# Reordering of the expert-placement steps in the vector engine's software pipeline of the routing stage (loop body and tail)

A Trainium2 kernel in raw Bass, reviewed for correctness before it was run.

## The reference

~~~python
import numpy as np
import jax
import jax.numpy as jnp
def _softmax(x, axis=-1):
    return jax.nn.softmax(x, axis=axis)
def _gelu(x):
    return jax.nn.gelu(x, approximate=True)
def _silu(x):
    return jax.nn.silu(x)
def _sigmoid(x):
    return jax.nn.sigmoid(x)
def _layernorm(x, axis=-1, eps=1e-05):
    m = jnp.mean(x, axis=axis, keepdims=True)
    v = jnp.var(x, axis=axis, keepdims=True)
    return (x - m) / jnp.sqrt(v + eps)
def _scatter_add(tgt, idx, src, axis=0):
    return tgt.at[idx].add(src)
def _segment_sum(src, seg, n):
    return jax.ops.segment_sum(src, seg, n)
kernel_name = 'mk_gnn_ffn_d2_gnn_r8_456778'
def setup_inputs(seed: int=0):
    np.random.seed(seed)
    _w = jnp.asarray
    def _rec_inputs():
        import jax
        import jax.numpy as jnp
        _gk = jax.random.key(seed)
        x = -0.0003713 + 1 * jax.random.normal(jax.random.fold_in(_gk, 1), (12500, 256), jnp.float32)
        _s = jax.random.randint(jax.random.fold_in(_gk, 2), (100000,), 0, 12500, jnp.int32)
        _d = jax.random.randint(jax.random.fold_in(_gk, 3), (100000,), 0, 12500, jnp.int32)
        _loop = jnp.arange(12500, dtype=jnp.int32)
        src = jnp.concatenate([_s, _d, _loop])
        dst = jnp.concatenate([_d, _s, _loop])
        _o = jnp.argsort(dst, stable=True)
        src = src[_o]
        dst = dst[_o]
        edge_type_8 = jax.random.randint(jax.random.fold_in(_gk, 13), (212500,), 0, 8, jnp.int32)
        edge_weight = jax.random.uniform(jax.random.fold_in(_gk, 14), (212500,), jnp.float32, 0.0, 1)
        return (x, src, dst, edge_type_8, edge_weight)
    x, src, dst, edge_type_8, edge_weight = _rec_inputs()
    def _L0_gnn_setup():
        import jax, jax.numpy as jnp
        import numpy as np
        N_NODES = 6250
        N_EDGES = 100000
        IN_FEAT = 256
        OUT_FEAT = 256
        NUM_RELS = 8
        NUM_BASES = 8
        SUBMAT_IN = IN_FEAT // NUM_BASES
        SUBMAT_OUT = OUT_FEAT // NUM_BASES
        key = jax.random.key(seed)
        k_h, k_w, k_src, k_dst, k_rel, k_norm = jax.random.split(key, 6)
        h = jax.random.normal(k_h, (N_NODES, IN_FEAT), dtype=jnp.float32)
        weight = jax.random.normal(k_w, (NUM_RELS, NUM_BASES * SUBMAT_IN * SUBMAT_OUT), dtype=jnp.float32) * 0.05
        edge_src = jax.random.randint(k_src, (N_EDGES,), 0, N_NODES, dtype=jnp.int32)
        edge_dst = jax.random.randint(k_dst, (N_EDGES,), 0, N_NODES, dtype=jnp.int32)
        edge_rel = jax.random.randint(k_rel, (N_EDGES,), 0, NUM_RELS, dtype=jnp.int32)
        edge_norm = jax.random.uniform(k_norm, (N_EDGES,), dtype=jnp.float32)
        return {'h': h, 'weight': weight, 'edge_src': edge_src, 'edge_dst': edge_dst, 'edge_rel': edge_rel, 'edge_norm': edge_norm}
    _L0_gnn_all = _L0_gnn_setup()
    _L0_gnn_in = {k: v for k, v in _L0_gnn_all.items() if k in ('weight',)}
    del _L0_gnn_all
    def _L0_ffn_setup():
        import jax, jax.numpy as jnp
        import numpy as np
        B, S, D = (8, 512, 256)
        H = 4 * D
        CAPACITY = 0.5
        key = jax.random.key(seed)
        ks = jax.random.split(key, 6)
        x = jax.random.normal(ks[0], (B, S, D), dtype=jnp.float32)
        attention_mask = jnp.zeros((B, 1, 1, S), dtype=jnp.float32)
        wr = jax.random.normal(ks[1], (D, 1), dtype=jnp.float32) * 0.02
        br = jnp.zeros((1,), dtype=jnp.float32)
        w1 = jax.random.normal(ks[2], (D, H), dtype=jnp.float32) * 0.02
        b1 = jnp.zeros((H,), dtype=jnp.float32)
        w2 = jax.random.normal(ks[3], (H, D), dtype=jnp.float32) * 0.02
        b2 = jnp.zeros((D,), dtype=jnp.float32)
        return {'x': x, 'attention_mask': attention_mask, 'wr': wr, 'br': br, 'w1': w1, 'b1': b1, 'w2': w2, 'b2': b2}
    _L0_ffn_all = _L0_ffn_setup()
    _L0_ffn_in = {k: v for k, v in _L0_ffn_all.items() if k in ('attention_mask', 'wr', 'br', 'w1', 'b1', 'w2', 'b2')}
    del _L0_ffn_all
    def _L1_gnn_setup():
        import jax, jax.numpy as jnp
        import numpy as np
        N = 12500
        E = 200000
        IN = 256
        H = 4
        C = 64
        key = jax.random.key(seed)
        k1, k2, k3, k4, k5, k6 = jax.random.split(key, 6)
        x = jax.random.normal(k1, (N, IN), dtype=jnp.float32)
        edge_index = jax.random.randint(k2, (2, E), 0, N, dtype=jnp.int64)
        W = jax.random.normal(k3, (IN, H * C), dtype=jnp.float32) * (1.0 / np.sqrt(IN))
        att_src = jax.random.normal(k4, (H, C), dtype=jnp.float32) * 0.1
        att_dst = jax.random.normal(k5, (H, C), dtype=jnp.float32) * 0.1
        bias = jax.random.normal(k6, (H * C,), dtype=jnp.float32) * 0.01
        return {'x': x, 'edge_index': edge_index, 'W': W, 'att_src': att_src, 'att_dst': att_dst, 'bias': bias}
    _L1_gnn_all = _L1_gnn_setup()
    _L1_gnn_in = {k: v for k, v in _L1_gnn_all.items() if k in ('W', 'att_src', 'att_dst', 'bias')}
    del _L1_gnn_all
    def _L1_ffn_setup():
        import jax, jax.numpy as jnp
        import numpy as np
        B, S, D, E, H, K = (4, 512, 256, 8, 512, 2)
        key = jax.random.key(seed)
        ks = jax.random.split(key, 6)
        x = jax.random.normal(ks[0], (B, S, D), jnp.float32)
        Wg = jax.random.normal(ks[1], (D, E), jnp.float32) * 0.02
        bg = jnp.zeros((E,), jnp.float32)
        W1 = jax.random.normal(ks[2], (E, D, H), jnp.float32) * 0.02
        b1 = jnp.zeros((E, H), jnp.float32)
        W2 = jax.random.normal(ks[3], (E, H, D), jnp.float32) * 0.02
        b2 = jnp.zeros((E, D), jnp.float32)
        return {'x': x, 'Wg': Wg, 'bg': bg, 'W1': W1, 'b1': b1, 'W2': W2, 'b2': b2}
    _L1_ffn_all = _L1_ffn_setup()
    _L1_ffn_in = {k: v for k, v in _L1_ffn_all.items() if k in ('Wg', 'bg', 'W1', 'b1', 'W2', 'b2')}
    del _L1_ffn_all
    return {'x': x, 'src': src, 'dst': dst, 'edge_type_8': edge_type_8, 'edge_weight': edge_weight, 'L0_gnn_weight': _L0_gnn_in['weight'], 'L0_ffn_attention_mask': _L0_ffn_in['attention_mask'], 'L0_ffn_wr': _L0_ffn_in['wr'], 'L0_ffn_br': _L0_ffn_in['br'], 'L0_ffn_w1': _L0_ffn_in['w1'], 'L0_ffn_b1': _L0_ffn_in['b1'], 'L0_ffn_w2': _L0_ffn_in['w2'], 'L0_ffn_b2': _L0_ffn_in['b2'], 'L1_gnn_W': _L1_gnn_in['W'], 'L1_gnn_att_src': _L1_gnn_in['att_src'], 'L1_gnn_att_dst': _L1_gnn_in['att_dst'], 'L1_gnn_bias': _L1_gnn_in['bias'], 'L1_ffn_Wg': _L1_ffn_in['Wg'], 'L1_ffn_bg': _L1_ffn_in['bg'], 'L1_ffn_W1': _L1_ffn_in['W1'], 'L1_ffn_b1': _L1_ffn_in['b1'], 'L1_ffn_W2': _L1_ffn_in['W2'], 'L1_ffn_b2': _L1_ffn_in['b2']}
def reference(x, src, dst, edge_type_8, edge_weight, L0_gnn_weight, L0_ffn_attention_mask, L0_ffn_wr, L0_ffn_br, L0_ffn_w1, L0_ffn_b1, L0_ffn_w2, L0_ffn_b2, L1_gnn_W, L1_gnn_att_src, L1_gnn_att_dst, L1_gnn_bias, L1_ffn_Wg, L1_ffn_bg, L1_ffn_W1, L1_ffn_b1, L1_ffn_W2, L1_ffn_b2):
    import jax
    import jax.numpy as jnp
    def _L0_gnn_ref(h, weight, edge_src, edge_dst, edge_rel, edge_norm):
        import jax, jax.numpy as jnp
        import numpy as np
        N_NODES = 6250
        N_EDGES = 100000
        IN_FEAT = 256
        OUT_FEAT = 256
        NUM_RELS = 8
        NUM_BASES = 8
        SUBMAT_IN = IN_FEAT // NUM_BASES
        SUBMAT_OUT = OUT_FEAT // NUM_BASES
        N, in_feat = h.shape
        R = weight.shape[0]
        msg = h[edge_src] * edge_norm[:, None]
        seg = edge_rel * N + edge_dst
        agg = jax.ops.segment_sum(msg, seg, num_segments=R * N)
        agg = agg.reshape(R, N, NUM_BASES, SUBMAT_IN)
        W = weight.reshape(R, NUM_BASES, SUBMAT_IN, SUBMAT_OUT)
        out = jnp.einsum('rnbi,rbio->nbo', agg, W)
        return out.reshape(N, NUM_BASES * SUBMAT_OUT)
    def _L0_ffn_ref(x, attention_mask, wr, br, w1, b1, w2, b2):
        import jax, jax.numpy as jnp
        import numpy as np
        B, S, D = (8, 512, 256)
        H = 4 * D
        CAPACITY = 0.5
        b, s, d = x.shape
        weights = (jnp.einsum('bsd,do->bso', x, wr) + br)[..., 0]
        k = max(1, int(CAPACITY * s))
        kk = k - 1 if k > 1 else 1
        _, idx = jax.lax.top_k(weights, k)
        sel_idx = idx[:, :kk]
        sel = jnp.take_along_axis(x, sel_idx[:, :, None], axis=1)
        h = jax.nn.gelu(jnp.einsum('bkd,dh->bkh', sel, w1) + b1)
        y = jnp.einsum('bkh,hd->bkd', h, w2) + b2
        w_sel = jnp.take_along_axis(weights, sel_idx, axis=1)
        y = y * w_sel[..., None]
        batch_idx = jnp.arange(b)[:, None]
        processed = jnp.zeros_like(x).at[batch_idx, sel_idx].set(y)
        return processed + x
    def _L1_gnn_ref(x, edge_index, W, att_src, att_dst, bias):
        import jax, jax.numpy as jnp
        import numpy as np
        N = 12500
        E = 200000
        IN = 256
        H = 4
        C = 64
        n = x.shape[0]
        loops = jnp.arange(n, dtype=edge_index.dtype)
        src = jnp.concatenate([edge_index[0], loops])
        dst = jnp.concatenate([edge_index[1], loops])
        xp = (x @ W).reshape(n, H, C)
        a_src = jnp.einsum('nhc,hc->nh', xp, att_src)
        a_dst = jnp.einsum('nhc,hc->nh', xp, att_dst)
        alpha = jax.nn.leaky_relu(a_src[src] + a_dst[dst], negative_slope=0.2)
        amax = jax.ops.segment_max(alpha, dst, num_segments=n)
        amax = jnp.where(jnp.isfinite(amax), amax, 0.0)
        ex = jnp.exp(alpha - amax[dst])
        denom = jax.ops.segment_sum(ex, dst, num_segments=n)
        w = ex / denom[dst]
        msg = xp[src] * w[..., None]
        agg = jax.ops.segment_sum(msg, dst, num_segments=n)
        out = agg.reshape(n, H * C) + bias
        return jax.nn.elu(out)
    def _L1_ffn_ref(x, Wg, bg, W1, b1, W2, b2):
        import jax, jax.numpy as jnp
        import numpy as np
        B, S, D, E, H, K = (4, 512, 256, 8, 512, 2)
        Bv, Sv, Dv = x.shape
        gate_scores = x @ Wg + bg
        _, idx = jax.lax.top_k(gate_scores, K)
        mask = jax.nn.one_hot(idx, E, dtype=x.dtype).sum(axis=-2)
        xf = x.reshape(-1, Dv)
        mf = mask.reshape(-1, E)
        h = jax.nn.gelu(jnp.einsum('td,edh->teh', xf, W1) + b1[None], approximate=False)
        y = jnp.einsum('teh,ehd->ted', h, W2) + b2[None]
        out = jnp.einsum('ted,te->td', y, mf)
        return out.reshape(Bv, Sv, Dv)
    edge_index = jnp.stack([src, dst])
    x = x + _L0_gnn_ref(_layernorm(x, axis=-1), L0_gnn_weight, src, dst, edge_type_8, edge_weight)
    x = x + _L0_ffn_ref(_layernorm(x, axis=-1)[None], L0_ffn_attention_mask, L0_ffn_wr, L0_ffn_br, L0_ffn_w1, L0_ffn_b1, L0_ffn_w2, L0_ffn_b2)[0]
    x = x + _L1_gnn_ref(_layernorm(x, axis=-1), edge_index, L1_gnn_W, L1_gnn_att_src, L1_gnn_att_dst, L1_gnn_bias)
    x = x + _L1_ffn_ref(_layernorm(x, axis=-1)[None], L1_ffn_Wg, L1_ffn_bg, L1_ffn_W1, L1_ffn_b1, L1_ffn_W2, L1_ffn_b2)[0]
    return x
_drawn_inputs = setup_inputs
def setup_inputs(seed=0):
    import zlib
    import numpy as np
    out = dict(_drawn_inputs(seed))
    spreads = {'L0_ffn_b1': (0.0, 0.8),
     'L0_ffn_b2': (0.0, 0.646),
     'L1_ffn_bg': (0.0, 0.1),
     'L1_ffn_b1': (0.0, 0.491),
     'L1_ffn_b2': (0.0, 0.1)}
    factors = {'L0_ffn_wr': 3.734,
     'L0_ffn_w1': 4.25,
     'L0_ffn_w2': 3.976,
     'L1_gnn_bias': 8.0,
     'L1_gnn_att_dst': 3.38}
    for name, (base, spread) in spreads.items():
        noise = np.random.default_rng([zlib.crc32(name.encode()), seed]).standard_normal(out[name].shape)
        drawn = base * np.exp(spread * noise) if base else spread * noise
        out[name] = jnp.asarray(drawn.astype(out[name].dtype))
    for name, factor in factors.items():
        out[name] = (out[name] * factor).astype(out[name].dtype)
    return out
~~~

## The kernel before

This version passed the check below.

Parts that the change does not touch are left out, as marked.

~~~python
from contextlib import ExitStack
import concourse.bass as bass
from concourse import mybir
F32 = mybir.dt.float32
I32 = mybir.dt.int32
ALU = mybir.AluOpType
ACT = mybir.ActivationFunctionType
AX = mybir.AxisListType
ds = bass.ds
P = 128
N = 12500
E = 212500
D = 256
HALVES = D // P
R = 8
NB, SB = 8, 32
H0 = 1024
KEEP = 12500 // 2 - 1
HEADS, CH = 4, 64
X, H1 = 8, 512
NT = -(-N // P)
NP = NT * P
ROW = -(-(-(-E // P)) // P) * P
CHUNKS = ROW
SPAN = 2
WIDE = SPAN * P
SPANS = CHUNKS // SPAN
ACC = NP + WIDE
KR = ROW // P
EPS = 1e-5
BIG = 1e30
U = 16
GRP = 4
ITER = CHUNKS // U
SELS = 4
PICKS = 8
PAIRS = NT // 2
CAP = NP + P
TILES = 2 * NT + X
RING = 7
# ... lines 41 to 49 left out
def wait_past(eng, semaphore, n):
    if not isinstance(n, int) or n > 0:
        eng.wait_ge(semaphore, n)
def gnn_kernel(nc, a, out):
    ctx = ExitStack()
    def dram(name, shape, dt=F32):
        return nc.dram_tensor(name, shape, dt, kind="Internal").ap()
# ... lines 57 to 65 left out
    with ctx:
        in_use = []
        def sem(name):
            in_use.append(nc.alloc_semaphore(name=name))
# ... lines 70 to 74 left out
        def at(stack, name, shape, dt=F32):
            return stack.enter_context(nc.sbuf_tensor(name, shape, dt))
        def bank(stack, name, *shape, banks=1):
            t = stack.enter_context(nc.psum_tensor(name, [P, 512 * banks], F32))
# ... lines 79 to 81 left out
            view = t[:, 0:size]
            return view.rearrange("p (a b) -> p a b", a=shape[0]) if len(shape) == 2 else view
        ident = at(ctx, "ident", [P, P])
        iota_i = at(ctx, "iota_i", [P, WIDE], I32)
# ... lines 86 to 108 left out
        with ExitStack() as st:
# ... lines 110 to 128 left out
            with nc.Block() as block:
# ... lines 130 to 190 left out
                def _(pe):
# ... lines 192 to 196 left out
                    def step(t, i, b, left):
                        pe.wait_ge(hT_ready, t + 1)
                        for k in range(HALVES):
# ... lines 200 to 202 left out
                            for c in range(R * P // 512):
                                mm = pe.matmul(psO[k][:, c * 512:(c + 1) * 512], hT[:, b, k, :],
                                               rel_w[:, k, c * 512:(c + 1) * 512], start=True, stop=True)
                            mm.then_inc(product[k], 1)
                    pe.wait_ge(w_in, 16)
# ... lines 208 to 210 left out
        def aggregate(name, table, sums, index, local, first, scale, per_head):
            with ExitStack() as st:
                rows = at(st, f"{name}_rows", [P, U, D])
                staged = at(st, f"{name}_staged", [P, U], I32)
                pick = at(st, f"{name}_pick", [P, PICKS, WIDE])
                apart = at(st, f"{name}_apart", [P, PICKS, WIDE]) if per_head else None
                scaled = at(st, f"{name}_scaled", [P, PICKS, D]) if per_head else None
                part = [bank(st, f"{name}_part{k}", HALVES, 512, banks=HALVES)[:, :, 0:WIDE] for k in range(SELS)]
                idx_taken, idx_ready, idx_seen = sem(f"{name}_idx_taken"), sem(f"{name}_idx_ready"), sem(f"{name}_idx_seen")
# ... lines 220 to 222 left out
                product, added, cleared = sem(f"{name}_product"), sem(f"{name}_added"), sem(f"{name}_cleared")
                rows_used, used_from = (rows_scaled, 0) if per_head else (product, 1)
                GROUPS = U // GRP
                with nc.Block() as block:
                    @block.scalar
                    def _(act):
                        def matrices(n, half, first_pass=False):
                            if not first_pass:
                                act.wait_ge(product, n * GRP - GRP + 1)
                            act.sem_inc(apart_go, 1)
# ... lines 233 to 241 left out
                        if per_head:
                            matrices(0, 0, True)
                            matrices(1, 1, True)
                        with act.Fori(1, ITER) as i:
                            for g in range(GROUPS):
# ... lines 247 to 258 left out
                    def _(pool):
                        def gathers(i, g, first_pass):
                            if not first_pass:
                                pool.wait_ge(rows_used, U * i - U + (g + 1) * GRP + used_from)
                            pool.wait_ge(idx_ready, GROUPS * i + g + 1)
# ... lines 264 to 269 left out
                        for g in range(GROUPS):
                            gathers(0, g, True)
                        with pool.Fori(1, ITER) as i:
                            for g in range(GROUPS):
                                gathers(i, g, False)
                    @block.tensor
                    def _(pe):
                        pe.sem_inc(product, 1)
                        with pe.Fori(0, ITER) as i:
                            for s in range(U):
                                c = i * U + s
                                if per_head:
                                    pe.wait_ge(rows_scaled, c + 1)
                                    pe.wait_ge(picked, i * GROUPS + s // GRP + 1)
                                else:
                                    pe.wait_ge(gathered[s], 16 * i + 16)
                                    pe.wait_ge(picked, c + 1)
                                if s % SPAN == 0:
                                    pe.wait_ge(added, i * (U // SPAN) + s // SPAN + 1)
                                for k in range(HALVES):
                                    left = scaled[:, s % PICKS, k * P:(k + 1) * P] if per_head else rows[:, s, k * P:(k + 1) * P]
                                    mm = pe.matmul(part[s // SPAN % SELS][:, k, :], left, pick[:, s % PICKS, :],
                                                   start=(s % SPAN == 0), stop=(s % SPAN == SPAN - 1))
                                mm.then_inc(product, 1)
                    @block.vector
                    def _(v):
# ... lines 296 to 312 left out
                        v.sem_inc(added, 3)
                        if not per_head:
                            matrix(0, 0)
                            matrix(1, 1)
                        v.wait_ge(cleared, 2)
                        with v.Fori(0, ITER) as i:
                            for s in range(0, U, 2 * SPAN):
                                d, w = i * (U // SPAN) + s // SPAN, s // SPAN
                                for j in range(2 * SPAN):
                                    if per_head:
                                        scaling(i, s + j)
                                    else:
                                        matrix(i * U + s + j + 2, (s + j + 2) % U)
                                both = v.value_load(first[0:1, ds(i * (U // SPAN // 2) + w // 2, 1)], min_val=0, max_val=2 ** 31 - 1)
# ... lines 327 to 530 left out
        with ExitStack() as st:
# ... lines 532 to 551 left out
            OPS = 9
            with nc.Block() as block:
# ... lines 554 to 565 left out
                def _(pe):
                    with pe.Fori(0, 33) as i:
                        pe.wait_ge(counted, i + 1)
                        pe.matmul(psC, ones[:, :], count[:, :], start=True, stop=True).then_inc(total, 1)
                    pe.wait_ge(counted, 34)
                    pe.wait_ge(tri, 1)
                    pe.matmul(psU, upto[:, :], same[:, :], start=True, stop=True)
                    pe.matmul(psA, ones[:, :], same[:, :], start=True, stop=True).then_inc(total, 1)
                @block.vector
                def _(v):
# ... lines 576 to 629 left out
        with ExitStack() as st:
            EXT = D + 2 * HEADS
# ... lines 632 to 749 left out
        CHANS = 2 * HEADS + 1 + HEADS
        share = at(chans, "share", [P, CHUNKS, HEADS])
        chan = at(chans, "chan", [P, CHANS, ROW])
        SRC, DST, LOOP, TOP = 0, HEADS, 2 * HEADS, 2 * HEADS + 1
        source = at(chans, "s6_source", [P, ROW], I32)
        with ExitStack() as st:
# ... lines 756 to 762 left out
            with nc.Block() as block:
# ... lines 764 to 795 left out
                def _(pool):
                    def gathers(i, g, first_pass):
                        if not first_pass:
                            pool.wait_ge(kept, U // GRP * i - U // GRP + g + 1)
                        pool.wait_ge(idx_ready, U // GRP * i + g + 1)
# ... lines 801 to 806 left out
                    for g in range(U // GRP):
                        gathers(0, g, True)
                    with pool.Fori(1, ITER) as i:
                        for g in range(U // GRP):
                            gathers(i, g, False)
        end_stage()
        with ExitStack() as st:
# ... lines 814 to 823 left out
            MAXES = HEADS + 1 + HEADS
# ... lines 825 to 836 left out
            TURNS = (MAXES, MAXES, HEADS, HEADS)
            with nc.Block() as block:
# ... lines 839 to 870 left out
                def _(v):
# ... lines 872 to 876 left out
                    def exchange(e, values, largest):
                        n, back = TURNS[e], e % 2
                        order = slice(None, None, -1 if back else 1)
                        then(v.tensor_copy(border[:, 1, 0:n], whole[:, back:back + 1].broadcast_to([P, n])))
                        v.tensor_copy(border[:, 0, 0:n], values).then_inc(border_ready, 1)
                        v.wait_ge(border_turned, e + 1)
                        then(v.tensor_copy(rowwise[0:n, 0, :], psB[0][0:n, :]))
                        if largest:
                            then(v.tensor_scalar(rowwise[0:n, 1, :], psB[1][0:n, :], 1.0, BIG, ALU.subtract, ALU.mult))
                        else:
                            then(v.tensor_copy(rowwise[0:n, 1, :], psB[1][0:n, :]))
                        none = -BIG if largest else 0.0
                        outside = slice(P, P + 1) if back else slice(0, 1)
                        inside = slice(0, P) if back else slice(1, P + 1)
                        then(v.memset(carry[0:n, outside], none))
                        v.tensor_tensor_scan(carry[0:n, inside][:, order], rowwise[0:n, 1, order], rowwise[0:n, 0, order], none,
                                             ALU.add if largest else ALU.mult, ALU.max if largest else ALU.add).then_inc(carry_ready, 1)
                        v.wait_ge(carry_turned, e + 1)
                        then(v.tensor_copy(start[:, 0:n], psS[:, 0:n]))
# ... lines 896 to 925 left out
                    for c in range(HEADS + 1):
                        then(v.tensor_tensor_scan(chan[:, DST + c, :], cut[:, :], chan[:, DST + c, :], -BIG, ALU.add, ALU.max))
                    exchange(0, chan[:, DST:DST + MAXES, ROW - 1:ROW].rearrange("p c o -> p (c o)"), True)
                    for c in range(MAXES):
                        then(v.tensor_tensor_scan(chan[:, DST + c, :], cut[:, :], chan[:, DST + c, :], start[:, c:c + 1], ALU.add, ALU.max))
                    to_all(1, DST, MAXES)
                    scores, dst_logits, tops = (chan[:, c:c + HEADS, :] for c in (SRC, DST, TOP))
                    for each in (scores, tops):
                        then(v.tensor_tensor(each, each, dst_logits, ALU.add))
                        for c in range(HEADS):
                            one = each[:, c, :]
                            then(v.scalar_tensor_tensor(out=one, in0=one, scalar=0.2, in1=one, op0=ALU.mult, op1=ALU.max))
                    v.tensor_tensor(scores, scores, tops, ALU.subtract).then_inc(scores_ready, 1)
                    v.wait_ge(scores_ready, 1)
# ... lines 940 to 962 left out
        with ExitStack() as st:
# ... lines 964 to 971 left out
            with nc.Block() as block:
# ... lines 973 to 981 left out
                def _(v):
                    v.wait_ge(edges_in, 16 * 5)
                    pair_up(v, first, alone, edges_ready)
                    v.tensor_tensor(local[:, :].rearrange("p (d j) -> p d j", j=SPAN),
                                    first_all[:, :].unsqueeze(2).broadcast_to([P, SPANS, SPAN]),
                                    ends[:, :].rearrange("p (d j) -> p d j", j=SPAN), ALU.subtract).then_inc(edges_ready, 1)
            aggregate("s8", xp_table, sums, index, local, first, share, True)
        end_stage()
        w1_b1 = at(ctx, "exp_w1_b1", [P, X, HALVES * H1 + H1 // P])
# ... lines 991 to 1001 left out
        with ExitStack() as st:
# ... lines 1003 to 1044 left out
            with nc.Block() as block:
# ... lines 1046 to 1067 left out
                def _(pool):
                    def step(t, i, b, left):
# ... lines 1070 to 1072 left out
                        pool.tensor_tensor(rstd[:, b, :], ve[:, b, :], neg_half[:, :], ALU.pow).then_inc(rstd_step, 1)
                        if not isinstance(t, int) or t > 1:
                            order(t - 2, b)
                        if not isinstance(t, int) or t > 4:
                            scatter(t - 5, 1 - b)
                    def order(t, b):
# ... lines 1079 to 1102 left out
                def _(act):
# ... lines 1104 to 1112 left out
                    def step(t, i, b, left):
# ... lines 1114 to 1117 left out
                            exp_below(t + 1, 1 - b)
                        act.wait_ge(turned, t + 1)
                        wait_past(act, scored, t - 1)
                        act.activation(hT[:, b, :, :], psH[b], ACT.Copy).then_inc(hT_ready, 1)
                        act.wait_ge(normed, t + 1)
                        act.wait_ge(held, t + 1)
                        act.sem_inc(kept_go, 1)
                        act.activation(sums[:, :, ds(t * P, P)], h[:, b, :].rearrange("p (k c) -> p k c", k=HALVES), ACT.Copy).then_inc(kept, 1)
                        if not isinstance(t, int) or t > 3:
                            move(t - 4, i - 2, b)
                    def move(t, i, b):
                        act.wait_ge(kept, t + 1)
                        act.wait_ge(placed, t + 1)
                        wait_past(act, scattered[b], 32 * i)
                        act.sem_inc(kept_go, 1)
                        act.activation(staged[:, b, :], slots[:, ds(t, 1), :].rearrange("p o j -> p (o j)"), ACT.Copy).then_inc(moved_done, 1)
                        act.activation(moved[:, b, :].rearrange("p (k c) -> p k c", k=HALVES), sums[:, :, ds(t * P, P)], ACT.Copy).then_inc(moved_done, 1)
                    hold(0, 0)
                    hold(1, 1)
                    exp_below(0, 0)
                    by_tiles(act, step, peel=3)
                    for t in range(NT - 4, NT):
                        move(t, t // 2, t % 2)
                @block.tensor
                def _(pe):
                    def unturn(t, b):
                        pe.wait_ge(held, t + 1)
                        for k in range(HALVES):
                            mm = pe.transpose(psX[b][:, k * P:(k + 1) * P], fixed[:, b, k, :], ident[:, :])
                        mm.then_inc(unturned, 1)
                    def number(t, b):
                        pe.wait_ge(masked, t + 1)
                        pe.matmul(psC[b][:, 0:X], upto[:, :], mask[:, b, :], start=True, stop=True)
                        pe.matmul(psC[b][:, X:2 * X], ones[:, :], mask[:, b, :], start=True, stop=True).then_inc(counted, 1)
                    def step(t, i, b, left):
                        if left == 2:
                            pe.wait_ge(z_done, t + 1)
                            unturn(t + 2, b)
                        pe.wait_ge(normed, t + 1)
                        wait_past(pe, hT_ready, t - 1)
                        for k in range(HALVES):
                            mm = pe.transpose(psH[b][:, k, :], h[:, b, k * P:(k + 1) * P], ident[:, :])
                        mm.then_inc(turned, 1)
                        pe.wait_ge(hT_ready, t + 1)
                        wait_past(pe, gated, t - 1)
                        for k in range(HALVES):
                            mm = pe.matmul(psR[b], hT[:, b, k, :], wg[:, k, :], start=(k == 0), stop=(k == HALVES - 1))
                        mm.then_inc(scored, 1)
                        if not isinstance(t, int) or t > 1:
                            number(t - 2, b)
                    unturn(0, 0)
                    unturn(1, 1)
                    pe.wait_ge(w_in, 48)
                    pe.wait_ge(const_i, 3)
                    by_tiles(pe, step, peel=3)
                    number(NT - 2, NT % 2)
                    number(NT - 1, (NT - 1) % 2)
                @block.vector
                def _(v):
                    def total(t, i, b):
                        v.wait_ge(unturned, t + 1)
                        v.tensor_tensor(z[:, b, :], psX[b], bias[:, :], ALU.add).then_inc(z_done, 1)
                    def positive(t, i, b):
                        v.wait_ge(x_in[b], 16 * i + 16)
                        v.wait_ge(z_done, t + 1)
                        v.scalar_tensor_tensor(out=part[:, b, :], in0=z[:, b, :], scalar=0.0, in1=x2[:, b, :],
                                               op0=ALU.max, op1=ALU.add).then_inc(part_done, 1)
                    def residual(t, i, b):
                        v.wait_ge(exp_done, t + 1)
                        v.wait_ge(part_done, t + 1)
                        wait_past(v, x3_out[b], 16 * i)
                        v.scalar_tensor_tensor(out=x3[:, b, :], in0=below[:, b, :], scalar=-1.0, in1=part[:, b, :],
                                               op0=ALU.add, op1=ALU.add).then_inc(x3_done, 1)
                    def stats(t, b):
                        v.wait_ge(x3_done, t + 1)
                        v.bn_stats(stat[:, b, :], x3[:, b, :]).then_inc(stats_done, 1)
                    def moment(t, b):
                        v.wait_ge(stats_done, t + 1)
                        v.sem_inc(stats_seen, 1)
                        v.bn_aggr(mv[:, b, :], stat[:, b, :]).then_inc(moments, 1)
                    def normalise(t, b):
                        v.wait_ge(rstd_step, 2 * t + 2)
                        wait_past(v, turned, t - 1)
                        wait_past(v, kept, t - 1)
                        v.tensor_scalar(h[:, b, :], x3[:, b, :], mv[:, b, 0:1], rstd[:, b, :],
                                        ALU.subtract, ALU.mult).then_inc(normed, 1)
                    def score(t, b):
                        v.wait_ge(scored, t + 1)
                        v.tensor_tensor(gate[:, b, :], psR[b], bg[:, :], ALU.add).then_inc(gated, 1)
                    def compare(t, b):
                        v.wait_ge(gated, t + 1)
                        other = gate[:, b, :].unsqueeze(1).broadcast_to([P, X, X])
                        own = gate[:, b, :].unsqueeze(2).broadcast_to([P, X, X])
                        v.tensor_tensor(ties[:, b, :, :], other, own, ALU.is_equal).then_inc(compared, 1)
                        v.tensor_tensor(wins[:, b, :, :], other, own, ALU.is_gt).then_inc(compared, 1)
                    def choose(t, b):
                        v.wait_ge(ordered, 2 * t + 2)
                        v.sem_inc(rank_go, 1)
                        v.tensor_reduce(rank[:, b, :], wins[:, b, :, :], AX.X, ALU.add).then_inc(ranked, 1)
                    def mark(t, b):
                        v.wait_ge(ranked, t + 1)
                        v.tensor_scalar(mask[:, b, :], rank[:, b, :], 2.0, None, ALU.is_lt).then_inc(masked, 1)
                        v.tensor_scalar(mask_all[:, ds(t, 1), :].rearrange("p o x -> p (o x)"), rank[:, b, :], 2.0, None, ALU.is_lt)
                    def assign(t, b):
                        v.wait_ge(counted, t + 1)
                        if not isinstance(t, int) or t > 0:
                            v.wait_ge(place_step, 5 * t)
                        v.tensor_tensor(place[:, b, :], psC[b][:, 0:X], count[:, :], ALU.add).then_inc(place_step, 1)
                    def count_on(t, b):
                        v.wait_ge(place_step, 5 * t + 1)
                        v.tensor_tensor(count[:, :], count[:, :], psC[b][:, X:2 * X], ALU.add).then_inc(place_step, 1)
                        v.tensor_copy(place_all[:, ds(t, 1), :].rearrange("p o x -> p (o x)"), place[:, b, :]).then_inc(place_step, 1)
                    def of_chosen(t, b):
                        v.wait_ge(place_step, 5 * t + 3)
                        v.tensor_tensor(place[:, b, :], place[:, b, :], mask[:, b, :], ALU.mult).then_inc(place_step, 1)
                    def two_places(t, b):
                        v.wait_ge(place_step, 5 * t + 4)
                        v.tensor_reduce(both[:, b, :], place[:, b, :], AX.X, ALU.add)
                        v.tensor_reduce(second[:, b, :], place[:, b, :], AX.X, ALU.max).then_inc(place_step, 1)
                    def note(t, b):
                        v.wait_ge(place_step, 5 * t + 5)
                        v.sem_inc(noted_go, 1)
                        v.tensor_copy(slots[:, ds(t, 1), 1], second[:, b, :])
                        v.tensor_tensor(slots[:, ds(t, 1), 0], both[:, b, :], second[:, b, :], ALU.subtract).then_inc(placed, 1)
                    def step(t, i, b, left):
                        one, two, three = (True, True, True) if not isinstance(t, int) else (t > 0, t > 1, t > 2)
                        if left:
                            total(t + 1, i + b, 1 - b)
                        if three:
                            assign(t - 3, 1 - b)
                        if left:
                            positive(t + 1, i + b, 1 - b)
                        if three:
                            count_on(t - 3, 1 - b)
                        normalise(t, b)
                        if three:
                            of_chosen(t - 3, 1 - b)
                        if two:
                            choose(t - 2, b)
                        if one:
                            score(t - 1, 1 - b)
                        if left:
                            residual(t + 1, i + b, 1 - b)
                        if two:
                            mark(t - 2, b)
                        if three:
                            two_places(t - 3, 1 - b)
                        if one:
                            compare(t - 1, 1 - b)
                        if left:
                            stats(t + 1, 1 - b)
                        if three:
                            note(t - 3, 1 - b)
                        if left:
                            moment(t + 1, 1 - b)
                    def last_places(t):
                        b = t % 2
                        assign(t, b)
                        count_on(t, b)
                        of_chosen(t, b)
                        two_places(t, b)
                        note(t, b)
                    v.wait_ge(const_i, 3)
                    v.tensor_scalar(lower[:, :, :], lower_i[:, :, :], 0.5, None, ALU.is_gt).then_inc(const, 1)
                    v.tensor_copy(base[:, :], base_i[:, :]).then_inc(const, 1)
                    v.tensor_copy(count[:, :], base_i[:, :]).then_inc(const, 1)
                    v.wait_ge(const, 3)
                    v.wait_ge(w_in, 48)
                    total(0, 0, 0)
                    positive(0, 0, 0)
                    residual(0, 0, 0)
                    stats(0, 0)
                    moment(0, 0)
                    by_tiles(v, step, peel=3)
                    score(NT - 1, (NT - 1) % 2)
                    compare(NT - 1, (NT - 1) % 2)
                    last_places(NT - 3)
                    for t in range(NT - 2, NT):
                        choose(t, t % 2)
                        mark(t, t % 2)
                        last_places(t)
        with ExitStack() as st:
            zeros = at(st, "s10_zeros", [P, D])
            line_i = at(st, "s10_line_i", [P, 1], I32)
            line = at(st, "s10_line", [P, 1])
            tile_i = at(st, "s10_tile_i", [1, TILES], I32)
            fill = at(st, "s10_fill", [P, X], I32)
            many_i = at(st, "s10_many_i", [P, X], I32)
            many = at(st, "s10_many", [P, X])
            end = at(st, "s10_end", [P, X])
            shift = at(st, "s10_shift", [P, X])
            both = at(st, "s10_both", [P, NT])
            second = at(st, "s10_second", [P, NT])
            over = at(st, "s10_over", [1, TILES, X])
            exp_f = at(st, "s10_exp_f", [1, TILES])
            begin = at(st, "s10_begin", [1, TILES])
            made10, zero_made, filled, step_done = sem("s10_made"), sem("s10_zero_made"), sem("s10_filled"), sem("s10_step_done")
            left_over_out, zeros_out = sem("s10_left_over_out"), sem("s10_zeros_out")
            with nc.Block() as block:
                @block.sync
                def _(sp):
                    sp.wait_ge(zero_made, 1)
                    sp.dma_start(exp_rows[X * CAP:X * CAP + X * P, :].rearrange("(k p) d -> p k d", p=P),
                                 zeros[:, :].unsqueeze(1).broadcast_to([P, X, D])).then_inc(left_over_out, 16)
                    sp.wait_ge(left_over_out, 16)
                @block.gpsimd
                def _(pool):
                    pool.iota(line_i[:, :], pattern=[[0, 1]], base=0, channel_multiplier=1).then_inc(made10, 1)
                    pool.iota(tile_i[:, :], pattern=[[1, TILES]], base=0, channel_multiplier=0).then_inc(made10, 1)
                    pool.wait_ge(zero_made, 1)
                    pool.wait_ge(filled, 1)
                    for e in range(X):
                        pool.indirect_dma_start(out=exp_rows[:, :], in_=zeros[:, :], in_offset=None,
                                                out_offset=bass.IndirectOffsetOnAxis(ap=fill[:, e:e + 1], axis=0)).then_inc(zeros_out, 16)
                    pool.wait_ge(zeros_out, 16 * X)
                @block.vector
                def _(v):
                    steps = [0]
                    def then(ins):
                        steps[0] += 1
                        ins.then_inc(step_done, 1)
                        v.wait_ge(step_done, steps[0])
                    v.memset(zeros[:, :], 0.0).then_inc(zero_made, 1)
                    v.wait_ge(made10, 2)
                    then(v.tensor_copy(line[:, :], line_i[:, :]))
                    v.tensor_scalar(fill[:, :], count[:, :], line[:, :], None, ALU.add).then_inc(filled, 1)
                    then(v.tensor_tensor(many[:, :], count[:, :], base[:, :], ALU.subtract))
                    then(v.tensor_scalar(many_i[:, :], many[:, :], float(P - 1), None, ALU.add))
                    then(v.tensor_scalar(many_i[:, :], many_i[:, :], P.bit_length() - 1, None, ALU.logical_shift_right))
                    then(v.tensor_copy(many[:, :], many_i[:, :]))
                    then(v.tensor_tensor_scan(end[:, :], ones[:, 0:X], many[:, :], 0.0, ALU.mult, ALU.add))
                    then(v.tensor_tensor(shift[:, :], end[:, :], many[:, :], ALU.subtract))
                    then(v.scalar_tensor_tensor(out=shift[:, :], in0=shift[:, :], scalar=float(P), in1=base[:, :],
                                                op0=ALU.mult, op1=ALU.subtract))
                    tile_of = tile_i[:, :].unsqueeze(2).broadcast_to([1, TILES, X])
                    then(v.tensor_tensor(over[:, :, :], tile_of, end[0:1, :].unsqueeze(1).broadcast_to([1, TILES, X]), ALU.is_ge))
                    then(v.tensor_reduce(exp_f[:, :], over[:, :, :], AX.X, ALU.add))
                    then(v.tensor_tensor(over[:, :, :], over[:, :, :], many[0:1, :].unsqueeze(1).broadcast_to([1, TILES, X]), ALU.mult))
                    then(v.tensor_reduce(begin[:, :], over[:, :, :], AX.X, ALU.add))
                    then(v.tensor_tensor(begin[:, :], tile_i[:, :], begin[:, :], ALU.subtract))
                    then(v.tensor_scalar(begin[:, :], begin[:, :], float(P), None, ALU.mult))
                    then(v.scalar_tensor_tensor(out=tile_row[:, :], in0=exp_f[:, :], scalar=float(CAP), in1=begin[:, :],
                                                op0=ALU.mult, op1=ALU.add))
                    then(v.tensor_scalar(tile_exp[:, :], exp_f[:, :], float(X - 1), None, ALU.min))
                    then(v.tensor_tensor(place_all[:, :, :], place_all[:, :, :], shift[:, :].unsqueeze(1).broadcast_to([P, NT, X]), ALU.add))
                    then(v.tensor_tensor(place_all[:, :, :], place_all[:, :, :], mask_all[:, :, :], ALU.mult))
                    then(v.tensor_reduce(both[:, :], place_all[:, :, :], AX.X, ALU.add))
                    then(v.tensor_reduce(second[:, :], place_all[:, :, :], AX.X, ALU.max))
                    then(v.tensor_tensor(slots[:, :, 0], both[:, :], second[:, :], ALU.subtract))
                    then(v.tensor_copy(slots[:, :, 1], second[:, :]))
        scores_of.close()
        with ExitStack() as st:
            rows = at(st, "s11_rows", [P, 2, D])
            hT = at(st, "s11_hT", [P, 2, HALVES, P])
            w1_now = at(st, "s11_w1_now", [P, 2, HALVES * H1 + H1 // P])
            w2_now = at(st, "s11_w2_now", [P, 2, H1 // P * D])
            b2_now = at(st, "s11_b2_now", [P, 2, D])
            hid = at(st, "s11_hid", [P, 2, H1 // P, P])
            y = at(st, "s11_y", [P, 2, D])
            psH = [bank(st, f"s11_psH{b}", HALVES, P) for b in range(2)]
            psG = [bank(st, f"s11_psG{b}", H1 // P, P) for b in range(2)]
            psY = [bank(st, f"s11_psY{b}", D) for b in range(2)]
            rows_in, y_out = [sem(f"s11_rows_in{b}") for b in range(2)], [sem(f"s11_y_out{b}") for b in range(2)]
            w1_go, w1_ready, w2_go, w2_ready, b2_ready = (sem(f"s11_{n}") for n in ("w1_go", "w1_ready", "w2_go", "w2_ready", "b2_ready"))
            turned, hT_ready, up_done, active, down_done, y_done = (sem(f"s11_{n}") for n in ("turned", "hT_ready", "up_done", "active", "down_done", "y_done"))
            def expert(eng, t):
                return eng.value_load(tile_exp[0:1, ds(t, 1)], min_val=0, max_val=X - 1)
            with nc.Block() as block:
                @block.sync
                def _(sp):
                    def load(t, b):
                        row = sp.value_load(tile_row[0:1, ds(t, 1)], min_val=0, max_val=X * CAP + X * P - P)
                        sp.dma_start(rows[:, b, :], exp_rows[ds(row, P), :]).then_inc(rows_in[b], 16)
                    def store(t, b):
                        sp.wait_ge(y_done, t + 1)
                        sp.dma_start(y_rows[ds(t * P, P), :], y[:, b, :]).then_inc(y_out[b], 16)
                    def step(t, i, b, left):
                        if left == 2:
                            sp.wait_ge(turned, t + 1)
                            load(t + 2, b)
                        if not isinstance(t, int) or t > 0:
                            store(t - 1, 1 - b)
                    load(0, 0)
                    load(1, 1)
                    by_tiles(sp, step, TILES // 2)
                    store(TILES - 1, (TILES - 1) % 2)
                    for b in range(2):
                        sp.wait_ge(y_out[b], 16 * (TILES // 2))
                @block.scalar
                def _(act):
                    def copy_hT(t, b):
                        act.wait_ge(turned, t + 1)
                        wait_past(act, up_done, t - 1)
                        act.activation(hT[:, b, :, :], psH[b], ACT.Copy).then_inc(hT_ready, 1)
                    def second_weights(t, b):
                        e = expert(act, t)
                        wait_past(act, down_done, t - 1)
                        act.sem_inc(w2_go, 1)
                        act.activation(w2_now[:, b, :], w2[:, ds(e, 1), :].rearrange("p o n -> p (o n)"), ACT.Copy).then_inc(w2_ready, 1)
                    def gelu(t, b):
                        act.wait_ge(up_done, t + 1)
                        wait_past(act, down_done, t - 1)
# ... lines 1420 to 1496 left out
        with ExitStack() as st:
# ... lines 1498 to 1505 left out
            ROUNDS = NT // RING
# ... lines 1507 to 1512 left out
            with nc.Block() as block:
# ... lines 1514 to 1543 left out
                def _(pool):
                    def step(i, s):
                        if not isinstance(i, int):
                            pool.wait_ge(total_done, i * RING - RING + s + 1)
                        pool.wait_ge(staged_done, i * RING + s + 1)
# ... lines 1549 to 1610 left out
def kernel(**inputs):
# ... lines 1612 to 1615 left out
    aps = {n[3:]: nc.dram_tensor(n, v.shape, mybir.dt.from_np(v.dtype), kind="ExternalInput").ap() for n, v in arrays.items()}
    out = nc.dram_tensor("out", (NP, D), F32, kind="ExternalOutput").ap()
# ... lines 1618 to 1621 left out
~~~

## The change

The vector engine's per-tile step interleaves normalisation, gating and a chain of five small dependent operations that hand each chosen row its place in its expert's list. The change spreads that chain wider over the step. `assign`, `count_on`, `of_chosen` and `two_places` each move later, and `note` slides into the next step as `note(t - 4, b)`. Each link then finds its predecessor's result already there instead of waiting on the pipeline. The tail after the loop is adapted to the extra stage of depth.

~~~diff
--- before.py
+++ after.py
@@ -1239,36 +1239,36 @@
                         v.sem_inc(noted_go, 1)
                         v.tensor_copy(slots[:, ds(t, 1), 1], second[:, b, :])
                         v.tensor_tensor(slots[:, ds(t, 1), 0], both[:, b, :], second[:, b, :], ALU.subtract).then_inc(placed, 1)
                     def step(t, i, b, left):
-                        one, two, three = (True, True, True) if not isinstance(t, int) else (t > 0, t > 1, t > 2)
+                        one, two, three, four = (True,) * 4 if not isinstance(t, int) else (t > 0, t > 1, t > 2, t > 3)
                         if left:
                             total(t + 1, i + b, 1 - b)
+                        if four:
+                            note(t - 4, b)
+                        if left:
+                            positive(t + 1, i + b, 1 - b)
+                        normalise(t, b)
                         if three:
                             assign(t - 3, 1 - b)
-                        if left:
-                            positive(t + 1, i + b, 1 - b)
-                        if three:
-                            count_on(t - 3, 1 - b)
-                        normalise(t, b)
-                        if three:
-                            of_chosen(t - 3, 1 - b)
                         if two:
                             choose(t - 2, b)
                         if one:
                             score(t - 1, 1 - b)
                         if left:
                             residual(t + 1, i + b, 1 - b)
+                        if three:
+                            count_on(t - 3, 1 - b)
                         if two:
                             mark(t - 2, b)
-                        if three:
-                            two_places(t - 3, 1 - b)
                         if one:
                             compare(t - 1, 1 - b)
+                        if three:
+                            of_chosen(t - 3, 1 - b)
                         if left:
                             stats(t + 1, 1 - b)
                         if three:
-                            note(t - 3, 1 - b)
+                            two_places(t - 3, 1 - b)
                         if left:
                             moment(t + 1, 1 - b)
                     def last_places(t):
                         b = t % 2
@@ -1290,9 +1290,10 @@
                     moment(0, 0)
                     by_tiles(v, step, peel=3)
                     score(NT - 1, (NT - 1) % 2)
                     compare(NT - 1, (NT - 1) % 2)
-                    last_places(NT - 3)
+                    note(NT - 4, NT % 2)
+                    note(NT - 3, (NT - 3) % 2)
                     for t in range(NT - 2, NT):
                         choose(t, t % 2)
                         mark(t, t % 2)
                         last_places(t)
~~~

## The check

The check is the build for the chip, then a run in the instruction-level simulator with its race detector on. The run must end, and the outputs must be finite and agree with the reference within bounds. The ways it can end:

A. it passes
B. a data race: two accesses to the same memory (SBUF, PSUM or DRAM) that nothing orders, a PSUM bank conflict among them
C. a semaphore race: a wait that different increments can meet, or an increment or clear that is not ordered with a wait and can change what the wait sees
D. deadlock or hang: instructions wait on each other for ever, whether the build finds the cycle, the simulator stops, or the run times out
E. NaN or inf turns up in an output or on the way
F. wrong values: finite, but they differ from the reference by more than the check allows
G. a read of memory that was never written or still holds another tile's data, or an access out of bounds
H. the build refuses the kernel: no space, an operand or instruction that the hardware rules do not allow, or a check of the builder such as low-precision accumulation
I. the chip stops the program with an error

## The review, before the run

**Range of the loop.** `NT` is ceil(12500/128) = 98, so `step` runs for t = 0..97. The other engines' tails confirm this. The tensor engine's step does `number(t - 2)` and its tail adds `number(NT - 2)` and `number(NT - 1)`. The scalar engine's step does `move(t - 4, ...)` and its tail starts at `NT - 4`. With `peel=3` pairs the dynamic steps begin at t = 6, so `(True,) * 4` is legitimate there.

**Chain semaphore `place_step`.** Only the vector engine increments it, five times per tile: `assign` 1, `count_on` 2, `of_chosen` 1, `two_places` 1. In the new body, step t runs `assign(t - 3)`, `count_on(t - 3)`, `of_chosen(t - 3)` and `two_places(t - 3)` in that order. Their waits 5t, 5t+1, 5t+3 and 5t+4 are each met by earlier code. `note(t - 4, b)` waits for 5(t-4)+5, reached at the end of the step before. The steady state is sound.

**Tail.** This place deserves the least trust.
- The last step, t = 97, runs `note(93)` and the four links for tile 94. `place_step` is then 5 × 95 = 475.
- Tile 95 (`NT - 3`) has had `choose` and `mark` in that step, but no `assign`, `count_on`, `of_chosen` or `two_places`.
- The old tail ran them through `last_places(NT - 3)`. The new tail replaces that line with `note(NT - 4, NT % 2)` and `note(NT - 3, (NT - 3) % 2)`.
- `note(94)` waits for 5·94+5 = 475 and passes.
- `note(95)` executes `v.wait_ge(place_step, 5 * t + 5)`, which is 480. The value is 475.
- The only instructions that could add the missing five are later on the same engine, in `last_places(NT - 2)`, behind this wait. No other engine touches `place_step`.

The vector engine therefore stops for ever. `placed` stays at 95, so the scalar engine's `move(95)` waits for 96 in vain. The tensor engine's `number(96)` waits for `masked` 97, which `mark(96)` would have given. Moving `note` back one stage only added `note(NT - 4)` to the tail. `last_places(NT - 3)` was still needed in full.

**Could something else fail earlier?**
- `both` and `second`: `note(t - 4, b)` reads half b in step t, and `two_places(t - 3, 1 - b)` writes the other half. Half b is rewritten in step t+1, behind `place_step` waits on vector instructions issued after `note`. Safe.
- `psC[b]`: `number(t - 2, b)` waits for `masked` t-1, from `mark(t - 2)` in step t. The previous readers, `assign(t - 4)` and `count_on(t - 4)`, ran in step t-1. Moving `count_on` behind `residual` leaves it ahead of the relevant `mark`, and the two halves are separate `psC` tensors. Safe.
- `mask[:, 1 - b]`: `of_chosen(t - 3, 1 - b)` reads it in step t, and `mark(t - 1, 1 - b)` rewrites it in step t+1. The tensor engine's read is covered by the `counted` wait in `assign(t - 3)`. Safe.
- `count`: read by `assign(t - 3)` only after `place_step` 5(t-3), hence after the previous `count_on`. Safe.
- `slots`: `move(t - 4)` waits for `placed` t-3. The vector engine issues `note(t - 4)` before `normalise(t)`, and the scalar engine waits for `normed` t+1 before `move`, so there is no cycle inside the loop.
- `assign` after `normalise`: `normalise(t)` waits on `rstd_step`, `turned` and `kept` of earlier work, none of which depends on `assign(t - 3)`. No cycle.
- Operands, shapes and dtypes are unchanged, so the build should accept it.

No race or bad read precedes the stall. Wrong values for tile 95 would need the wait to pass, and it cannot.

Chances: A 2%, B 1%, C 1%, D 93%, E 0.5%, F 1.5%, G 0.5%, H 0.4%, I 0.1%.

Forecast: D

## The result

The version deadlocked.

~~~text
DeadlockException: Deadlock detected!
simulate(): machine quiescent with 21 timeline(s) still parked — deadlock:
  core 0 I-4539: parked on SemWait { wait: SyncWait { sync_type: semaphore, id: 138, ant_name: Some("s9_moved_done"), wait_mode: sem_ge_imm, wait_value: Some(192), wait_reg: None }, receive_overhead_ns: 8 }
  core 0 I-4828: parked on SemWait { wait: SyncWait { sync_type: semaphore, id: 135, ant_name: Some("s9_placed"), wait_mode: sem_ge_imm, wait_value: Some(96), wait_reg: None }, receive_overhead_ns: 4 }
  core 0 I-5005: parked on DeviceAcquire { device: Engine { engine: PE, component: WAIT_STAGE }, role: OTHER, parts: DeviceParts { mask: 65535, mode: 0 } }
  core 0 I-5005: parked on SemWait { wait: SyncWait { sync_type: semaphore, id: 132, ant_name: Some("s9_masked"), wait_mode: sem_ge_imm, wait_value: Some(97), wait_reg: None }, receive_overhead_ns: 29 }
  core 0 I-5006: parked on DeviceAcquire { device: Engine { engine: PE, component: WAIT_STAGE }, role: OTHER, parts: DeviceParts { mask: 65535, mode: 0 } }
  core 0 I-5008: parked on DeviceAcquire { device: Engine { engine: PE, component: WAIT_STAGE }, role: OTHER, parts: DeviceParts { mask: 65535, mode: 0 } }
  core 0 I-5009: parked on DeviceAcquire { device: Engine { engine: PE, component: WAIT_STAGE }, role: OTHER, parts: DeviceParts { mask: 65535, mode: 0 } }
  core 0 I-5510: parked on SemWait { wait: SyncWait { sync_type: semaphore, id: 134, ant_name: Some("s9_place_step"), wait_mode: sem_ge_imm, wait_value: Some(480), wait_reg: None }, receive_overhead_ns: 11 }
  core 0 I-5558: parked on DeviceAcquire { device: Engine { engine: PE, component: WAIT_STAGE }, role: OTHER, parts: DeviceParts { mask: 65535, mode: 0 } }
  core 0 I-5567: parked on SemWait { wait: SyncWait { sync_type: semaphore, id: 97, ant_name: Some("barrier_Pool_Activation_PE_DVE_SP_release"), wait_mode: sem_ge_imm, wait_value: Some(1), wait_reg: None }, receive_overhead_ns: 0 }
  Core 0: DVE waits for an instruction of its own.
  The program has branches, so an instruction said to be still to come may never run.
  Core 0: DVE is stuck at I-5510 (EventSemaphore, just before kernel.py:1240): s9_place_step (Sem134) is 475 and must be >= 480. DVE I-5521 (TensorTensor, kernel.py:1225) would add 1, but comes 8 instructions after this wait, on the same engine; 9 more instructions would add to it.
[cut]
~~~

## The repair

A later version passed the same check. Against the failing version:

~~~diff
--- before.py
+++ after.py
@@ -1286,19 +1286,19 @@
                     total(0, 0, 0)
                     positive(0, 0, 0)
                     residual(0, 0, 0)
                     stats(0, 0)
                     moment(0, 0)
                     by_tiles(v, step, peel=3)
                     score(NT - 1, (NT - 1) % 2)
                     compare(NT - 1, (NT - 1) % 2)
                     note(NT - 4, NT % 2)
-                    note(NT - 3, (NT - 3) % 2)
+                    last_places(NT - 3)
                     for t in range(NT - 2, NT):
                         choose(t, t % 2)
                         mark(t, t % 2)
                         last_places(t)
         with ExitStack() as st:
             zeros = at(st, "s10_zeros", [P, D])
             line_i = at(st, "s10_line_i", [P, 1], I32)
             line = at(st, "s10_line", [P, 1])
             tile_i = at(st, "s10_tile_i", [1, TILES], I32)
~~~

## Why

**The fault.** The tail after the loop was shortened by the wrong amount. `last_places(NT - 3)` runs `assign`, `count_on`, `of_chosen`, `two_places` and `note` for one tile. The change replaced it with two calls of `note` alone:

`note(NT - 4, NT % 2)`
`note(NT - 3, (NT - 3) % 2)`

In the new loop body only `note` lags by one more tile. `assign`, `count_on`, `of_chosen` and `two_places` still run for `t - 3`. `NT` is 98, so the last step (t = 97) runs `note` for tile 93 and the other four links for tile 94. Two things are then owed before the last two tiles: `note` for tile 94, and the whole chain for tile 95. The new tail paid the first, but gave tile 95 only its `note`.

**The arithmetic.** `place_step` rises by five per tile: one in `assign`, two in `count_on`, one in `of_chosen`, one in `two_places`. Tiles 0 to 94 make 95 × 5 = 475. `note` waits with `v.wait_ge(place_step, 5 * t + 5)`:

- For tile 94 it needs 475 and passes.
- For tile 95 it needs 480 and does not.

The tool reports "s9_place_step (Sem134) is 475 and must be >= 480", just before kernel.py:1240. That is the `v.tensor_copy(slots...` line of `note`. The next instruction that would add is at kernel.py:1225, the add in `assign`. The tool counts one such instruction and nine more, ten in all, which is two tiles of five: `last_places` for tiles 96 and 97. All ten follow the wait on the same engine, so nothing can raise the value.

**Who waits for whom.** In code order the vector engine has `note(95)`, then `choose(96)`, `mark(96)` and `last_places(96)`. Three other stalls follow from the first:

- The parked wait on `s9_placed` for 96 is the one in `move(95)`. `placed` gains one per `note`, and only tiles 0 to 94 were noted.
- The parked wait on `s9_masked` for 97 is the one in `number(96)` on the tensor engine. `mark(96)` stands behind the stuck wait.
- The parked wait on `s9_moved_done` for 192 fits two increments per `move` over tiles 0 to 95. The code that waits there is left out.

**The repair.** The one changed line puts `last_places(NT - 3)` back in place of the second `note`. Its four links raise `place_step` from 475 to 480, its own `note` passes, and `assign(96)`, which needs 5 × 96 = 480, passes too. `assign(95)` waits for `counted` 96. The tensor engine supplies that from `number(95)` in its last step, after `mark(95)` in the vector engine's last step, so no new cycle arises.

This cures the fault and does not silence the check: tile 95 gets its places again. Deleting `note(NT - 3, ...)` alone would not have helped (not run), because `assign(96)` would wait for 480 at 475.

The retained line `note(NT - 4, NT % 2)` is needed, since `note(94)` has left the loop. The new order inside `step` is untouched by the repair, and the repaired version passed, so that order is not the cause.

**Not settled.** Which engine is parked at the barrier, and what the cut part of the message says, cannot be read from what is printed. Neither alters the cause.

## On a chip

A chip would hang here too: the vector engine's program waits for an increment that only its own later instructions make, so the run would end in a timeout (not run on a chip). This rests on the code and on the Trainium skill's page "Debugging Trainium Hangs", which names unsatisfiable semaphore waits as a cause of hangs.

## The review in hindsight

The review was right, and the deciding step was counting what the loop leaves unfinished: "Tile 95 (`NT - 3`) has had `choose` and `mark` in that step, but no `assign`, `count_on`, `of_chosen` or `two_places`." From that it derived 475 against 480, the exact numbers in the tool's message. It also named the waits on `placed` for 96 and `masked` for 97.

Its remaining checks of the loop body are consistent with the repaired version, which keeps that order and passed.

One statement was wider than its support. "No other engine touches `place_step`" was made although some of the pool and scalar engines' code in that block is left out. The result bears it out: the tool names one increment on the vector engine and counts nine more, and ten is what `last_places` makes for tiles 96 and 97.

## What to carry to other kernels

When one stage of a software pipeline is moved to a later step, list for each stage the last tile the loop handles, and check that the tail runs exactly the rest. Delaying one link adds that link's call to the tail; it does not pay for the other links of the next tile. With a chained semaphore, work out its value at loop exit, carry it through the tail call by call, and compare it with each wait on the way. A wait that only later instructions on the same engine can meet is a hang.
